# A change to a kernel

A Trainium2 kernel in raw Bass. Each change is traced through the code before it is run; then its result is given, and at the end why.

## The inputs

From the reference program:

~~~python
kernel_name = 'mk_early_fusion_d2_tok_img768_r4_1d703c'
~~~

The reference program's inputs, by name, type and shape:

~~~text
x: float32 [32, 3, 128, 128]
txt: float32 [32, 32, 192]
L0_tok_weight: float32 [192, 3, 16, 16]
L0_tok_move_bias: float32 [3]
L0_attn_Wq: float32 [192, 192]
L0_attn_bq: float32 [192]
L0_attn_Wk: float32 [192, 192]
L0_attn_bk: float32 [192]
L0_attn_Wv: float32 [192, 192]
L0_attn_bv: float32 [192]
L0_attn_Wo: float32 [192, 192]
L0_attn_bo: float32 [192]
L0_ffn_slots: float32 [64, 192]
L0_ffn_scale: float32 [64]
L0_ffn_fc1_weight: float32 [64, 192, 768]
L0_ffn_fc1_bias: float32 [64, 768]
L0_ffn_fc2_weight: float32 [64, 768, 192]
L0_ffn_fc2_bias: float32 [64, 192]
L0_ffn_norm_weight: float32 [192]
L1_attn_Wq: float32 [192, 192]
L1_attn_Wk: float32 [192, 192]
L1_attn_Wv: float32 [192, 192]
L1_ffn_Wr: float32 [192, 8]
L1_ffn_W1: float32 [8, 192, 768]
L1_ffn_b1: float32 [8, 768]
L1_ffn_W2: float32 [8, 768, 192]
L1_ffn_b2: float32 [8, 192]
~~~

## The kernel

This version passes the check below. Parts that the changes do not touch are left out, as marked.

~~~python
from contextlib import ExitStack
import itertools
import numpy as np
import concourse.bass as bass
from concourse import mybir
F32 = mybir.dt.float32
BF16 = mybir.dt.bfloat16
F32R = mybir.dt.float32r
ALU = mybir.AluOpType
ACT = mybir.ActivationFunctionType
AX = mybir.AxisListType
B = 32
# ... lines 13 to 92 left out
def build(nc, A):
    with ExitStack() as ctx:
# ... lines 95 to 99 left out
        g.ident = sb("ident", [128, 128])
# ... lines 101 to 120 left out
        g.ps = psum
# ... lines 122 to 217 left out
def embed(nc, A, g):
# ... lines 219 to 224 left out
    with ExitStack() as ctx:
# ... lines 226 to 244 left out
        def _(sp):
# ... lines 246 to 255 left out
            sp.dma_start(g.ident[:, :], A["ident"]).then_inc(g.s_const, 16)
# ... lines 257 to 320 left out
def attention0(nc, A, g):
    with ExitStack() as ctx:
# ... lines 323 to 467 left out
        def _(pe):
            pe.wait_ge(g.s_const, 16)
            pe.wait_ge(s_sl, 4)
            for k in range(2):
                mm = pe.transpose(slT_ps[:, k, :], sl[:, k * HALF:(k + 1) * HALF], g.ident[0:NS, 0:NS])
# ... lines 473 to 476 left out
            def transpose_x(b, i):
# ... lines 478 to 480 left out
                for hf in range(2):
                    mm = pe.transpose(bank_x[0:HALF, hf * T:(hf + 1) * T], xn[:, i % 2, hf * HALF:(hf + 1) * HALF],
                                      g.ident[0:T, 0:T])
# ... lines 484 to 514 left out
            def turn(b, i, r):
                for j in range(HG):
                    mm = pe.transpose(bank_pT[r][:, j * T:(j + 1) * T], p[:, i % 2, r * HG + j, :], g.ident[0:T, 0:T])
# ... lines 518 to 556 left out
def keep_clock(pe, g, n, cols=N_CLOCK):
    pe.wait_ge(g.s_ring[0], 16)
    for _ in range(n):
        pe.matmul(g.ps[:, 3, 0:cols], g.ident[:, :], g.ring[0][:, 0:cols], start=True, stop=True)
def dispatch(nc, A, g):
# ... lines 562 to 564 left out
    with ExitStack() as ctx:
# ... lines 566 to 716 left out
        def _(pe):
            def transpose_x(q, i):
                item(pe, s_u, q, 2)
                reused(pe, s_xTs, q, 2)
                for b in range(2):
                    for k in range(2):
                        mm = pe.transpose(b_x[i % 2][:, b, k, :], u[:, q * 2 + b, k * HALF:(k + 1) * HALF],
                                          g.ident[0:T, 0:T])
# ... lines 725 to 731 left out
            def transpose_logits(q, i):
                item(pe, s_lg, q)
                reused(pe, s_dsub, q, 1)
                for b in range(CH):
                    mm = pe.transpose(b_lgT[:, b, :], lg[:, q * CH + b, :],
                                      g.ident[0:T, 0:T])
                mm.then_inc(s_lgT, 1)
            def transpose_weights(q, i):
                item(pe, s_d, q)
                reused(pe, s_dTs, q, 1)
                for b in range(CH):
                    mm = pe.transpose(b_dT[:, b, :], dm[:, i, b, :], g.ident[0:NS, 0:NS])
# ... lines 744 to 746 left out
                for b in range(CH):
                    for r in range(2):
                        mm = pe.matmul(b_cT[64 * r:64 * r + 64, b, :], lg[:, q * CH + b, :], g.ident[0:T, 0:T],
# ... lines 750 to 767 left out
def slot_ffn(nc, A, g):
    with ExitStack() as ctx:
# ... lines 770 to 879 left out
        def _(pe):
# ... lines 881 to 898 left out
            def turn(gr):
                pe.wait_ge(s_hid_a, 2 * gr + 2)
                pe.wait_ge(s_hid_v, 2 * gr + 2)
                for q in range(3):
                    if gr >= 1:
                        pe.wait_ge(s_hb, 3 * (gr - 1) + q + 1)
                    for m in range(4):
                        r, k = (4 * q + m) // FC, (4 * q + m) % FC
                        mm = pe.transpose(b_hT[q][:, 128 * m:128 * (m + 1)], hid[:, r, 128 * k:128 * (k + 1)], g.ident[:, :])
# ... lines 908 to 952 left out
def attention1(nc, A, g):
    with ExitStack() as ctx:
# ... lines 955 to 1119 left out
        def _(pe):
            def transpose_x(b, i):
                item(pe, s_xn, b)
                reused(pe, s_xTs, b, 1)
                for k in range(2):
                    mm = pe.transpose(b_x[:, k, :], xn[:, i % 2, k * HALF:(k + 1) * HALF], g.ident[0:T, 0:T])
                mm.then_inc(s_xTp, 1)
            def transpose_qk(b, i):
                item(pe, s_rot, b)
                reused(pe, s_rTs, b, 1)
                for m in range(4):
                    mm = pe.transpose(b_rT[:, m, :], ra[:, i % 2, m * HALF:(m + 1) * HALF], g.ident[0:T, 0:T])
                mm.then_inc(s_rTp, 1)
            def transpose_p(b, i):
                item(pe, s_exp, b)
                reused(pe, s_pTs, b, 1)
                pe.transpose(b_pT, p[:, i % 2, :], g.ident[0:T, 0:T]).then_inc(s_pTp, 1)
# ... lines 1137 to 1160 left out
            def turn_h(b, i):
# ... lines 1162 to 1164 left out
                for k in range(2):
                    mm = pe.transpose(b_hT[:, k, :], hn[:, i, k * HALF:(k + 1) * HALF], g.ident[0:T, 0:T])
# ... lines 1167 to 1181 left out
def route(nc, A, g):
    with ExitStack() as ctx:
# ... lines 1184 to 1187 left out
        iota, padrow, before, tokid = g.iota, g.padrow, g.before, g.tokid
# ... lines 1189 to 1191 left out
        both = sb("both", [T, B, NE])
# ... lines 1193 to 1290 left out
                src = g.lg if k == 0 else lg2
                link(v.tensor_reduce(m[:, k, :], src[:, :, :], AX.X, ALU.max))
                link(v.tensor_tensor(key[:, :, :], src[:, :, :], wide(m[:, k, :], NE), ALU.is_equal))
                link(v.scalar_tensor_tensor(key[:, :, :], key[:, :, :], -float(NE), experts, ALU.mult, ALU.add))
                if k == 1:
                    v.wait_ge(s_gates, 1)
                link(v.tensor_reduce(place[:, 0, :], key[:, :, :], AX.X, ALU.min))
                link(v.tensor_tensor(oh[:, k, :, :], key[:, :, :], wide(place[:, 0, :], NE), ALU.is_equal))
                if k == 0:
                    v.tensor_scalar(gates[:, :, 2], place[:, 0, :], float(NE), None, ALU.add).then_inc(s_gates, 1)
                    link(v.scalar_tensor_tensor(lg2[:, :, :], oh[:, 0, :, :], -1e30, g.lg[:, :, :], ALU.mult, ALU.add))
            v.tensor_tensor(ex[:, :], m[:, 1, :], m[:, 0, :], ALU.subtract).then_inc(s_d, 1)
            v.tensor_tensor(both[:, :, :], oh[:, 0, :, :], oh[:, 1, :, :], ALU.add).then_inc(s_both, 1)
            v.wait_ge(s_ex, 1)
            link(v.tensor_scalar(c[:, 1, :], ex[:, :], 1.0, None, ALU.add))
            link(v.reciprocal(c[:, 0, :], c[:, 1, :]))
            link(v.tensor_tensor(c[:, 1, :], ex[:, :], c[:, 0, :], ALU.mult))
            v.tensor_copy(gates[:, :, 0], c[:, 1, :]).then_inc(s_gates, 1)
            v.tensor_tensor(gates[:, :, 1], c[:, 0, :], c[:, 1, :], ALU.subtract).then_inc(s_gates, 1)
            v.wait_ge(s_pre, 1)
            link(v.tensor_copy(cnt[:, :, :], b_cnt))
            link(v.tensor_tensor_scan(cum[:, :, :].rearrange("p e b -> p (e b)"), ones[:, :],
                                      cnt[:, :, :].rearrange("p e b -> p (e b)"), 0.0, ALU.mult, ALU.add))
            upto_, n_, tiles, ctiles, shift = (e8[:, i, :] for i in range(5))
            start = e8[:, 5, :]
            link(v.tensor_copy(upto_, cum[:, :, B - 1]))
            link(v.memset(start, 0.0))
            link(v.tensor_copy(e8[:, 5, 1:NE], e8[:, 0, 0:NE - 1]))
            link(v.tensor_tensor(n_, upto_, start, ALU.subtract))
            link(v.tensor_scalar(tiles, n_, 1.0 / 128, 127.0 / 128 - 0.5 + 1.0 / 256, ALU.mult, ALU.add))
            link(v.tensor_scalar(tiles, tiles, MAGIC, None, ALU.add))
            link(v.tensor_scalar(tiles, tiles, -MAGIC, None, ALU.add))
            link(v.tensor_tensor_scan(ctiles, ones[:, 0:NE], tiles, 0.0, ALU.mult, ALU.add))
            link(v.tensor_tensor(shift, ctiles, tiles, ALU.subtract))
            link(v.scalar_tensor_tensor(shift, shift, 128.0, start, ALU.mult, ALU.subtract))
            link(v.tensor_tensor(pos, pos, cnt[0:T, :, :], ALU.subtract))
            link(v.tensor_tensor(pos, b_intra, pos, ALU.add))
            link(v.tensor_tensor(pos, pos, wide(shift[0:T, :], B), ALU.add))
            for k in range(2):
                link(v.tensor_tensor(key[:, :, :], pos.rearrange("p e b -> p b e"), oh[:, k, :, :], ALU.mult))
                link(v.tensor_reduce(place[:, k, :], key[:, :, :], AX.X, ALU.add))
            link(v.tensor_scalar(tile[:, :, :], place[:, :, :], 1.0 / 128, -0.5 + 1.0 / 256, ALU.mult, ALU.add))
            link(v.tensor_scalar(tile[:, :, :], tile[:, :, :], MAGIC, None, ALU.add))
            link(v.tensor_scalar(tile[:, :, :], tile[:, :, :], -MAGIC, None, ALU.add))
            link(v.scalar_tensor_tensor(row[:, :, :], tile[:, :, :], -128.0, place[:, :, :], ALU.mult, ALU.add))
            link(v.tensor_copy(tile_b[:, :, :], tile[:, :, :]))
            v.wait_ge(s_many, 2)
            def along(x, n):
                return x.unsqueeze(1).broadcast_to([T, n, PART])
            for q in range(NP):
                i, k = q % 2, q * PART // B
                cols = slice(PART * q % B, PART * q % B + PART)
                if q >= 2:
                    v.wait_ge(s_part, q - 1)
                v.tensor_tensor(occ[:, i, :, :], many[:, 0:NTILES, :], along(tile_b[:, k, cols], NTILES),
                                ALU.is_equal).then_inc(s_occ, 1)
                v.tensor_tensor(ohp[:, i, :, :], many[:, :, :], along(row[:, k, cols], 128), ALU.is_equal).then_inc(s_ohp, 1)
                v.wait_ge(s_occ, q + 1)
                v.tensor_scalar(info[:, i, 0, :, :], occ[:, i, :, :], tokid[:, 0:1], None, ALU.mult).then_inc(s_ohp, 1)
                v.tensor_tensor(info[:, i, 1, :, :], occ[:, i, :, :], along(number[:, cols], NTILES), ALU.mult).then_inc(s_ohp, 1)
            link(v.tensor_tensor(tge[:, :, :], wide(iota[:, 0:NTILES], NE),
                                 ctiles.unsqueeze(1).broadcast_to([128, NTILES, NE]), ALU.is_ge))
            link(v.tensor_reduce(g.tef[:, :], tge[:, :, :], AX.X, ALU.add))
            link(v.tensor_scalar(g.tef[:, :], g.tef[:, :], float(NE - 1), None, ALU.min))
            link(v.tensor_copy(g.te[:, :], g.tef[:, :]))
            v.wait_ge(s_list, 1)
            link(v.tensor_copy(lst[:, 0, :], b_list[:, 0, :]))
            link(v.tensor_scalar(lst[:, 1, :], lst[:, 0, :], 1.0, None, ALU.min))
            link(v.scalar_tensor_tensor(lst[:, 2, :], b_list[:, 1, :], float(T), lst[:, 0, :], ALU.mult, ALU.add))
            link(v.scalar_tensor_tensor(lst[:, 2, :], lst[:, 1, :], padrow[:, 1:2], lst[:, 2, :], ALU.mult, ALU.add))
            link(v.tensor_scalar(g.idx[:, :], lst[:, 2, :], padrow[:, 0:1], None, ALU.add))
        @block.tensor
        def _(pe):
            pe.wait_ge(s_both, 1)
            flat = both[:, :, :].rearrange("p b e -> p e b")
            pe.matmul(b_intra, before[:, :], flat, start=True, stop=True)
            pe.matmul(b_cnt, ones[0:T, 0:128], flat, start=True, stop=True).then_inc(s_pre, 1)
            for q in range(NP):
                pe.wait_ge(s_ohp, (NCH + 1) * (q + 1))
                for j in range(PART):
# ... lines 1371 to 1376 stand in the diff
            return g.phase_sem("x_" + name)
        def sb(name, shape, dt=F32):
            return ctx.enter_context(nc.sbuf_tensor("x_" + name, shape, dt))
        N2 = F // 2
        xg = sb("xg", [128, NX, DX])
        one = sb("one", [128, 128])
        x_hi = sb("x_hi", [128, 2, 128], F32R)
        x_lo = sb("x_lo", [128, 2, 128], F32R)
        hid = sb("hid", [128, F])
        h_hi = sb("h_hi", [128, FC, 128], F32R)
        h_lo = sb("h_lo", [128, FC, 128], F32R)
        b2 = sb("b2", [128, NE, D])
        ys = sb("ys", [128, 2, D])
        mine = sb("mine", [128, UNROLL])
        cw = sb("cw", [128, UNROLL])
        s_mine, s_cw = sem("mine"), sem("cw")
        (s_b2, s_mem, s_one, s_lo_v, s_sum, s_xTp, s_xh, s_xl, s_h1, s_r0, s_r1, s_hTp, s_hh, s_hl, s_y, s_ya, s_ys) = (
            sem(n) for n in ("b2", "mem", "one", "lo_v", "sum", "xTp", "xh", "xl", "h1", "r0", "r1", "hTp", "hh", "hl", "y", "ya",
                             "ys"))
        s_x, s_add = g.s_x, g.s_add
        b_x = g.ps[:, 0, 0:256].rearrange("p (k t) -> p k t", k=2)
        b_h = [g.ps[:, 1 + n, 0:N2] for n in range(2)]
        b_hT = [g.ps[:, 3 + n, 0:3 * 128].rearrange("p (k t) -> p k t", k=3) for n in range(2)]
        b_y = [g.ps[:, 5 + i, 0:2 * D].rearrange("p (two d) -> p two d", two=2) for i in range(2)]
        n_early = len(g.pieces)
        on_pool = [n for n in range(len(g.late_pieces)) if n % 2 == 1]
        on_vector = [n for n in range(len(g.late_pieces)) if n % 2 == 0]
        block = ctx.enter_context(nc.Block())
        @block.sync
        def _(sp):
            sp.dma_start(b2[:, :, :], A["moe_b2"].unsqueeze(0).broadcast_to([128, NE, D])).then_inc(s_b2, 16)
# ... lines 1408 to 1416 stand in the diff
                        pool.wait_ge(s_xTp, t - NX + 1)
                        pool.wait_ge(s_cw, t - NX + 1)
# ... lines 1419 to 1424 stand in the diff
                        _, full, hi, lo = g.late_pieces[n]
                        pool.tensor_tensor(lo, full, hi.bitcast(F32), ALU.subtract).then_inc(g.s_lo, 1)
                i = t - 4
                if i >= 0:
                    pool.wait_ge(s_ys, i + 1)
                    if i >= 1:
                        pool.wait_ge(s_add, 16 * i)
                    pool.indirect_dma_start(out=A["out"][:, :],
                                            out_offset=bass.IndirectOffsetOnAxis(ap=g.idx[:, i:i + 1], axis=0),
                                            in_=ys[:, i % 2, :], in_offset=None, compute_op=ALU.add).then_inc(s_add, 16)
            pool.wait_ge(s_add, 16 * NTILES)
        @block.scalar
        def _(act):
            def x_copy(i, u):
                item(act, s_xTp, i)
                reused(act, s_h1, i, 1, 2)
                act.activation(x_hi[:, :, :], b_x, ACT.Copy).then_inc(s_xh, 1)
            def relu(i, u):
                reused(act, s_hTp, i, 1, 2)
                act.wait_ge(s_h1, i * 2 + 1)
                act.activation(hid[:, 0:N2], b_h[0], ACT.Relu).then_inc(s_r0, 1)
            def turn_copy(i, u):
                reused(act, s_y, i, 1)
                for n in range(2):
                    act.wait_ge(s_hTp, i * 2 + n + 1)
                    act.activation(h_hi[:, 3 * n:3 * n + 3, :], b_hT[n], ACT.Copy).then_inc(s_hh, 1)
            def weigh(i, u):
                item(act, s_ya, i)
                item(act, s_cw, i)
                act.activation(ys[:, u % 2, :], ys[:, u % 2, :], ACT.Copy, scale=cw[:, u:u + 1]).then_inc(s_ys, 1)
            steps(act, NTILES, [(relu, 1), (x_copy, 0), (turn_copy, 1), (weigh, 2)])
        @block.vector
        def _(v):
            for n in on_vector:
                v.wait_ge(g.s_hi, n_early + n + 1)
                _, full, hi, lo = g.late_pieces[n]
                v.tensor_tensor(lo, full, hi.bitcast(F32), ALU.subtract).then_inc(s_lo_v, 1)
            v.wait_ge(s_b2, 16)
            def x_rest(i, u):
                item(v, s_xh, i)
                v.tensor_tensor(x_lo[:, 0, :], b_x[:, 0, :], x_hi[:, 0, :].bitcast(F32), ALU.subtract)
                v.tensor_tensor(x_lo[0:64, 1, :], b_x[0:64, 1, :], x_hi[0:64, 1, :].bitcast(F32),
                                ALU.subtract).then_inc(s_xl, 1)
            def gate(i, u):
                item(v, s_xh, i)
                v.tensor_tensor(mine[:, u:u + 1], xg[:, u, DK + 2:DK + 3], g.tef[:, bass.ds(i, 1)], ALU.is_equal).then_inc(s_mine, 1)
                item(v, s_mine, i)
                reused(v, s_ys, i, UNROLL)
                v.scalar_tensor_tensor(cw[:, u:u + 1], xg[:, u, DK + 1:DK + 2], mine[:, u:u + 1], xg[:, u, DK:DK + 1],
                                       ALU.mult, ALU.add).then_inc(s_cw, 1)
            def relu(i, u):
                reused(v, s_hTp, i, 1, 2)
                v.wait_ge(s_h1, i * 2 + 2)
                v.tensor_scalar(hid[:, N2:F], b_h[1], 0.0, None, ALU.max).then_inc(s_r1, 1)
            def turn_rest(i, u):
                for n in range(2):
                    v.wait_ge(s_hh, i * 2 + n + 1)
                    v.tensor_tensor(h_lo[:, 3 * n:3 * n + 3, :], b_hT[n], h_hi[:, 3 * n:3 * n + 3, :].bitcast(F32),
                                    ALU.subtract).then_inc(s_hl, 1)
            def add_bias(i, u):
                e = v.value_load(g.te[0:1, bass.ds(i, 1)], min_val=0, max_val=NE - 1)
                item(v, s_y, i)
                if not isinstance(i, int) or i >= 2:
                    v.wait_ge(s_add, i * 16 - 16)
                v.tensor_tensor(ys[:, u % 2, :].unsqueeze(1), b_y[u % 2][:, 0, :].unsqueeze(1), b2[:, bass.ds(e, 1), :],
                                ALU.add).then_inc(s_sum, 1)
                item(v, s_sum, i)
                v.tensor_tensor(ys[:, u % 2, :], b_y[u % 2][:, 1, :], ys[:, u % 2, :], ALU.add).then_inc(s_ya, 1)
# ... lines 1493 to 1498 stand in the diff
            regs = [pe.alloc_register(f"tile_expert{u}") for u in range(UNROLL)]
            def pick(i, u):
                pe.reg_load(regs[u], g.te[0:1, bass.ds(i, 1)])
            def expert(u):
                return pe.snap(regs[u], min_val=0, max_val=NE - 1)
            def weights(w, rows, e, cols):
                return w[0:rows, bass.ds(e, 1), cols].rearrange("p a f -> p (a f)")
            def transpose_x(i, u):
                if isinstance(i, int):
                    pe.wait_ge(s_x[u], 16 * (i // NX + 1))
                else:
                    pe.wait_ge(s_x[u], (i - u) * (16 // NX) + 16)
                reused(pe, s_xl, i, 1)
                for k in range(2):
                    mm = pe.transpose(b_x[:, k, :], xg[:, u, k * 128:(k + 1) * 128], g.ident[:, :])
                mm.then_inc(s_xTp, 1)
            def first(i, u):
                e = expert(u)
                item(pe, s_xl, i)
                terms = ((x_hi, 0, g.w_lo["a"], 128), (x_hi, 0, g.w_hi["a"], 128), (x_lo, 0, g.w_hi["a"], 128),
                         (x_hi, 1, g.w_lo["b"], 128), (x_lo, 1, g.w_hi["b"], 66))
                for n in range(2):
                    for m, (x, k, w, rows) in enumerate(terms):
                        mm = pe.matmul(b_h[n], x[0:rows, k, :], weights(w, rows, e, slice(n * N2, (n + 1) * N2)),
                                       start=(m == 0), stop=(m == len(terms) - 1))
                    mm.then_inc(s_h1, 1)
            def turn(i, u):
                item(pe, s_r0, i)
                item(pe, s_r1, i)
                reused(pe, s_hl, i, 1, 2)
                for n in range(2):
                    for k in range(3):
                        c = 3 * n + k
                        mm = pe.transpose(b_hT[n][:, k, :], hid[:, c * 128:(c + 1) * 128], g.ident[:, :])
                    mm.then_inc(s_hTp, 1)
            def second(i, u):
                if isinstance(i, int) and i == 0:
                    pe.wait_ge(g.s_lo, n_early + len(on_pool))
                    pe.wait_ge(s_lo_v, len(on_vector))
                e = expert(u)
                reused(pe, s_ya, i, 2)
                for k in range(FC):
                    pe.wait_ge(s_hl, i * 2 + k // 3 + 1)
                    pe.matmul(b_y[u % 2], h_hi[:, k, :], g.w_pairs[:, :, k, bass.ds(e, 1), :].rearrange("p two a d -> p two (a d)"),
                              start=(k == 0), stop=False)
                    mm = pe.matmul(b_y[u % 2][:, 1, :], h_lo[:, k, :], g.w_pairs[:, 1, k, bass.ds(e, 1), :].rearrange(
                        "p a d -> p (a d)"), start=False, stop=(k == FC - 1))
                mm.then_inc(s_y, 1)
            steps(pe, NTILES, [(pick, 0), (transpose_x, 0), (second, 2), (turn, 1), (first, 0)])
def lay_out(i):
    a = {k: np.asarray(v) for k, v in i.items()}
    x = a["x"]
    xs = np.zeros_like(x)
    xs[:, :, 1:, 1:] = x[:, :, :-1, :-1]
    n = 128 // PATCH
    xs = xs.reshape(B, CIN, n, PATCH, n, PATCH).transpose(3, 5, 1, 0, 2, 4).reshape(KC, 128, B * n * n)
    w = a["L0_tok_weight"].transpose(2, 3, 1, 0).reshape(KP, D)
    kw = (np.arange(KP) // CIN) % PATCH
    q = {
        "x_patches": xs,
        "txt": a["txt"],
        "tok_w": w,
        "tok_move": np.tile(a["L0_tok_move_bias"], KP // CIN).reshape(KC, 128).T,
        "tok_keep": (kw != 0).astype(np.float32).reshape(KC, 128).T,
        "ident": np.eye(128, dtype=np.float32),
        "head_mask": np.kron(np.ones((HH // 2, 1)), np.kron(np.eye(2), np.ones((DH, 1)))).astype(np.float32),
        "a0_wqk": np.concatenate([np.concatenate([a["L0_attn_Wq"], a["L0_attn_Wk"]], 1),
                                  np.concatenate([a["L0_attn_bq"], a["L0_attn_bk"]])[None]], 0),
        "a0_wv": np.concatenate([a["L0_attn_Wv"], a["L0_attn_bv"][None]], 0),
        "a0_bo": a["L0_attn_bo"],
    }
    by_place = np.arange(NS).reshape(2, NGR, SC).transpose(0, 2, 1).reshape(NS)
    q.update({"norm_w": a["L0_ffn_norm_weight"], "slots": a["L0_ffn_slots"][by_place],
              "slot_scale": a["L0_ffn_scale"][by_place], "fc2_b": a["L0_ffn_fc2_bias"][by_place]})
    w1 = a["L0_ffn_fc1_weight"].reshape(2, NGR, 2, 2, KQ, 64, F)
    q["slot_w1"] = w1.transpose(1, 2, 0, 5, 3, 4, 6).reshape(2 * NGR, 128, UNIT)
    w2 = a["L0_ffn_fc2_weight"].reshape(2, NGR, SC, FC, 128, D)
    q["slot_w2"] = w2.transpose(1, 0, 4, 2, 3, 5).reshape(2 * NGR, 128, UNIT)
    q["slot_b1"] = a["L0_ffn_fc1_bias"].reshape(2, NGR, SC, FC, 128).transpose(4, 1, 0, 3, 2).reshape(128, NS * FC)
    theta = np.float32(10000.0) ** (-2.0 * np.arange(D // 2, dtype=np.float32) / np.float32(D))
# ... lines 1579 to 1616 left out
~~~

## The check

Each version is built for the chip and then run in the instruction-level simulator with its race detector on. The run must end, and the outputs must be finite and agree with the reference within bounds. A version can fail by a data race, a semaphore race, a deadlock, NaN or inf, wrong values, a read of memory that it has not written, or a refusal by the build. The simulator fills memory that was never written with NaN and refuses most reads of bytes that still belong to an earlier tile.

## Change 1, to the kernel above

~~~diff
--- before.py
+++ after.py
@@ -1371,6 +1371,8 @@
                     mm = pe.matmul(b_list, ohp[:, q % 2, :, j], info[:, q % 2, :, :, j], start=(q == 0 and j == 0),
                                    stop=(q == NP - 1 and j == PART - 1))
                 mm.then_inc(s_list if q == NP - 1 else s_part, 1)
+            for _ in range(34):
+                pe.transpose(g.ps[:, 7, 0:128], g.ident[:, :], g.ident[:, :])
 def expert_tiles(nc, A, g):
     with ExitStack() as ctx:
         def sem(name):
@@ -1408,9 +1410,6 @@
         @block.gpsimd
         def _(pool):
             pool.memset(one[:, :], 1.0).then_inc(s_mem, 1)
-            pool.wait_ge(s_mem, 1)
-            pool.tensor_copy(x_lo[64:128, 1, :], one[64:128, :]).then_inc(s_one, 1)
-            pool.wait_ge(s_one, 1)
             for t in range(NTILES + 4):
                 if t < NTILES:
                     if t >= NX:
@@ -1419,6 +1418,9 @@
                     pool.indirect_dma_start(out=xg[:, t % NX, :], out_offset=None, in_=A["xtab"][:, :],
                                             in_offset=bass.IndirectOffsetOnAxis(ap=g.idx[:, t:t + 1], axis=0)
                                             ).then_inc(s_x[t % NX], 16)
+                if t == 0:
+                    pool.wait_ge(s_mem, 1)
+                    pool.tensor_copy(x_lo[64:128, 1, :], one[64:128, :]).then_inc(s_one, 1)
                 if t == NX - 1:
                     for n in on_pool:
                         pool.wait_ge(g.s_hi, n_early + n + 1)
@@ -1493,6 +1495,8 @@
             steps(v, NTILES, [(relu, 1), (x_rest, 0), (turn_rest, 1), (add_bias, 2), (gate, 0)])
         @block.tensor
         def _(pe):
+            for _ in range(12):
+                pe.transpose(g.ps[:, 7, 0:128], g.ident[:, :], g.ident[:, :])
             pe.wait_ge(s_one, 1)
             pe.wait_ge(g.s_lo, n_early)
             pe.wait_ge(g.s_b1r, 32)
~~~

### Trace

1. Hunks, in order.
- Hunk 1: at the end of `route`'s tensor program, 34 `pe.transpose` calls write `g.ps[:, 7, 0:128]` from `g.ident`, with no increment.
- Hunk 2: in `expert_tiles`, gpsimd loses `wait_ge(s_mem, 1)`, the `tensor_copy` into `x_lo[64:128, 1, :]`, and `wait_ge(s_one, 1)` before the loop.
- Hunk 3: the `s_mem` wait and the copy return inside the loop at `t == 0`, after the first gather; the own wait on `s_one` does not return.
- Hunk 4: 12 of the same transposes come before PE's `wait_ge(s_one, 1)`.

2. Are the operands of the new transposes legal? `g.ident` is [128, 128] with the F32 default of its neighbours' helper, and `slot_ffn` already transposes a 128-row `hid` slice against `g.ident[:, :]`. The output is 128 fp32 columns, 512 bytes of one 2 KiB bank, in PSUM. Input and identity come from SBUF. The shapes agree: 128 by 128.

3. Who wrote `g.ident`? `sp.dma_start(g.ident[:, :], A["ident"]).then_inc(g.s_const, 16)` in `embed`; PE itself executes `pe.wait_ge(g.s_const, 16)` in `attention0`, long before `route`. The tensor is allocated in `build`, whose context encloses the phases. No printed line writes it again, so both reads see landed data.

4. Do the repeated writes to bank 7 race each other? There are 34 writes, then 12, all on PE, at one address and one full-array tile position. The Trainium skill's PSUM page states that MATMULs start and complete in program order, so PSUM writes land in issue order. A transpose is a matmul in transpose mode. `keep_clock` has the same form with bank 3. No row tiles differ, since each uses all 128 rows.

5. Could hunk 1 collide with another engine in bank 7? After the last `mm.then_inc(s_list, 1)`, Vector runs `v.tensor_copy(lst[:, 0, :], b_list[:, 0, :])` and later reads `b_list[:, 1, :]`, unordered with the 34 transposes. A shared bank would be a conflict even at different columns. The lines that place `b_list`, `b_intra` and `b_cnt` are left out. Vector's reads of the latter two precede the `s_ohp` increments in the in-order Vector program, and PE waits for the last `s_ohp` count of `(NCH + 1) * NP` before the tail. Only `b_list` therefore matters, and nothing printed puts it in bank 7.

6. Could hunk 4 collide? Banks in `expert_tiles`: `b_x` 0, `b_h` 1 and 2, `b_hT` 3 and 4, `b_y` 5 and 6. Bank 7 has no user there. A `first_mm` clear covers only its own bank, so the accumulations in 1, 2, 5 and 6 keep their bits.

7. Gpsimd, first trips. At t = 0: memset of `one` raises `s_mem` to 1, the gather fills `xg[:, 0, :]` and adds 16 to `s_x[0]`, then `pool.wait_ge(s_mem, 1)`, then the copy raises `s_one` to 1. The read of `one` is behind the memset's completion, as the GPSIMD rule on separate Q7 cores asks. At t = 1 the next gather goes out and needs nothing from `x_lo`. At t = NX - 1 the late subtractions touch `lo`, `full` and `hi`, which are weight pieces. At larger t the waits on `s_xTp` and `s_cw` are unchanged.

8. Does the dropped own wait on `s_one` leave any reader loose? Rows 64 and 65 of `x_lo` plane 1 are read by `(x_lo, 1, g.w_hi["b"], 66)` in `first`, on PE, and PE passed `pe.wait_ge(s_one, 1)` beforehand. Vector writes `x_lo[0:64, 1, :]` and plane 0, disjoint from partitions 64 to 127 of plane 1. No later printed Pool instruction reads or rewrites that area. The increment from 0 to 1 has one source and one waiter, so no count is ambiguous.

9. Can the move deadlock? PE's first tile needs `s_one` and `s_x[0]`, both produced at t = 0 with no PE count required, because `t >= NX` is false. The gather's `g.idx` comes from the previous phase, as with the earlier placement. PE's 12 transposes wait on nothing. Pool's first wait on `s_xTp` is at t = NX, after `s_one` is signalled.

10. Values: nothing reads bank 7 in `expert_tiles`, and the ones reach `x_lo` before use. If `b_list` avoids bank 7, outputs are unchanged. The riskiest new access is the `route` tail against Vector's `b_list` reads, which only the unseen placement closes. The move of the copy is closed by `pe.wait_ge(s_one, 1)`. With no fault in the printed lines, the forecast is that the version passes, with a bank conflict as the remaining risk.

Verdict before the run: it passes the check (chance of passing: 83 in 100).

### Result

The version failed with a data race.

~~~text
RaceCondition: Serialization hazard (Pool instruction with Q7 core 4 reading SBUF partitions 64-79 then Pool instruction with Q7 core 0 reading SBUF partitions 64-79): the earlier instruction completes at semaphore $106 >= 16 and engine Pool has only waited for $106 >= 0 when the current instruction issues; two Q7 cores both reading, or both writing, the same 16 SBUF partitions at the same time can corrupt data and hang the Pool engine (seen on trn2 hardware). Make the Pool engine wait for the earlier instruction's completion before it issues the current one.
Earlier instruction:
I-7476 :  PL DMACopy out=[dt.float32@x_xg_set:[[1036, 128], [1, 259]]] in=[dt.float32@xtab_set:[[259, 3200], [1, 259]], dt.uint32@idx_set:[[55, 128], [1, 1]], R[Pool_last_index_7474]] queue=qPoolDynamic mode=Copy oob_is_err=True cce_op=AluOpType.bypass single_packet=False ant_dge_precooked=False  update:S[s_x0]+=16
Current instruction:
I-7478 :  PL TensorCopy wait:S[x_mem]>=1 out=[dt.float32r@x_x_lo_set+16512:[[256, 64], [1, 128]]] in=[dt.float32@x_one_set+8192:[[128, 64], [1, 128]]]  update:S[x_one]++1
~~~

## Trying a fix

The message pairs I-7476, the gather of t = 0, with I-7478, the moved copy. The gather reads `g.idx` from partition 0, so Q7 core 4 serves partitions 64-79. The copy reads `one[64:128, :]`; cores count from the operand's start, so core 0 serves 64-79. The gather completes at `s_x0` 16; Pool has waited for 0, and `wait_ge(s_mem, 1)` covers only the memset. Hunk 3, placing the copy behind the gather, set this off. The t = 1 gather would meet the copy likewise, since hunk 2 dropped the own wait on `s_one`. A repair must order both pairs or align the cores. Copying all 128 partitions aligns them and lets gathers proceed without waits; Vector overwrites partitions 0-63 of plane 1 before `first` reads them.

~~~diff
--- before.py
+++ after.py
@@ -1421,5 +1421,5 @@
                 if t == 0:
                     pool.wait_ge(s_mem, 1)
-                    pool.tensor_copy(x_lo[64:128, 1, :], one[64:128, :]).then_inc(s_one, 1)
+                    pool.tensor_copy(x_lo[:, 1, :], one[:, :]).then_inc(s_one, 1)
                 if t == NX - 1:
                     for n in on_pool:
~~~

From partition 0, core 4 serves 64-79 in the copy and in the gathers on both sides, so the hazard has no pair left. The new risk is the overlap with Vector's writes to `x_lo[0:64, 1, :]`. It is ordered: `s_one` holds PE, whose transposes raise `s_xTp`, ScalarE then raises `s_xh`, and `x_rest` waits for it. No count changes. The unseen bank of `b_list` remains the larger doubt. Chance of passing: 86 in 100.

The patched version passed the check.

The run confirms the pair is gone with the gather still first and the added transposes kept; the version was not run on a chip. It cures the fault without a new wait, at the price of a redundant write to partitions 0-63. The clash with the t = 1 gather was never run alone. "A repair must order both pairs or align the cores" is too narrow: issuing the copy from an engine without Q7 cores would also do. That Vector's writes come after the wider copy rests on `item`, whose body is left out; the passing run agrees with it.

## Why change 1 failed

The rule, from the message, goes by partitions and not by bytes: two Q7 cores must not both read, or both write, the same 16 at once. Before the change the copy preceded every gather, and `pool.wait_ge(s_one, 1)` held the first gather until it completed. A chip is at risk too: the message reports such corruption and hangs, and the Trainium skill's GPSIMD page makes consecutive Pool instructions no barrier.

The trace in hindsight. Step 7 went wrong. It applied the rule on separate Q7 cores only to memset and copy: "The read of `one` is behind the memset's completion". It treated the gather as an access to `xg` alone, although Pool also reads `g.idx` for it.

Step 7 also passed the gather at t = 1 because it "needs nothing from `x_lo`", and step 8 dismissed the dropped `s_one` wait by byte overlap. Neither looked at which cores serve the partitions.

Step 10 therefore named the wrong riskiest access. Its "The move of the copy is closed by `pe.wait_ge(s_one, 1)`" is false, since that wait holds PE and orders the copy against neither the gather of t = 0 nor the one at t = 1, and so is its premise of "no fault in the printed lines". The step 5 worry about bank 7 did not appear: the patched version keeps the added transposes and passed the simulator, which settles nothing about a chip.

To carry over. When a Pool instruction, an indirect DMA included, moves near another Pool instruction or loses a wait beside one, map the Q7 cores of each operand, counted in a compute instruction from the operand's start partition. Where two different cores would both read, or both write, the same 16 partitions, look for a wait on the earlier instruction's completion before the later one issues, even where the bytes are disjoint.
